# A change to a kernel

A Trainium2 kernel in raw Bass. Each change is traced through the code before it is run; then its result is given, and at the end why.

## The inputs

From the reference program:

~~~python
kernel_name = 'mk_recurrent_d1_jaxref_r8_135a6a'
_drawn_inputs = setup_inputs
def setup_inputs(seed: int=0):
    np.random.seed(seed)
    _w = jnp.asarray
    def _L0_attn_setup():
        import jax, jax.numpy as jnp
        import numpy as np
        NH = 16
        key = jax.random.key(seed)
        ks = jax.random.split(key, 5)
        B, T, D = (2, 256, 256)
        scale = 0.02
        return {'x': jax.random.normal(ks[0], (B, T, D), dtype=jnp.float32), 'Wq': jax.random.normal(ks[1], (D, D), dtype=jnp.float32) * scale, 'Wk': jax.random.normal(ks[2], (D, D), dtype=jnp.float32) * scale, 'Wv': jax.random.normal(ks[3], (D, D), dtype=jnp.float32) * scale, 'Wo': jax.random.normal(ks[4], (D, D), dtype=jnp.float32) * scale}
    _L0_attn_in = _L0_attn_setup()
    def _L0_ffn_setup():
        import jax, jax.numpy as jnp
        import numpy as np
        DIM = 256
        HID = 704
        ZERO_POINT = 128.0
        def _qlinear(x, wq, scale):
            W = (wq.astype(jnp.float32) - ZERO_POINT) * scale[:, None]
            return jnp.einsum('bsd,hd->bsh', x, W)
        key = jax.random.key(seed)
        ks = jax.random.split(key, 7)
        B, S = (4, 256)
        sg = jax.random.uniform(ks[1], (HID,)) * (0.02 / np.sqrt(DIM)) + 0.0001
        su = jax.random.uniform(ks[3], (HID,)) * (0.02 / np.sqrt(DIM)) + 0.0001
        sd = jax.random.uniform(ks[5], (DIM,)) * (0.02 / np.sqrt(HID)) + 0.0001
        return {'x': jax.random.normal(ks[0], (B, S, DIM), dtype=jnp.float32), 'wq_gate': jax.random.randint(ks[2], (HID, DIM), 0, 32, dtype=jnp.int32), 's_gate': sg, 'wq_up': jax.random.randint(ks[4], (HID, DIM), 0, 32, dtype=jnp.int32), 's_up': su, 'wq_down': jax.random.randint(ks[6], (DIM, HID), 0, 32, dtype=jnp.int32), 's_down': sd}
    _L0_ffn_in = _L0_ffn_setup()
    _d = {'L0_attn_x': _L0_attn_in['x'], 'L0_attn_Wq': _L0_attn_in['Wq'], 'L0_attn_Wk': _L0_attn_in['Wk'], 'L0_attn_Wv': _L0_attn_in['Wv'], 'L0_attn_Wo': _L0_attn_in['Wo'], 'L0_ffn_wq_gate': _L0_ffn_in['wq_gate'], 'L0_ffn_s_gate': _L0_ffn_in['s_gate'], 'L0_ffn_wq_up': _L0_ffn_in['wq_up'], 'L0_ffn_s_up': _L0_ffn_in['s_up'], 'L0_ffn_wq_down': _L0_ffn_in['wq_down'], 'L0_ffn_s_down': _L0_ffn_in['s_down']}
    _x0 = _d['L0_attn_x']
    _d['L0_attn_x'] = jax.random.normal(jax.random.fold_in(jax.random.key(seed), 1), (4, 512, 256), dtype=_x0.dtype)
    del _x0
    return _d
def setup_inputs(seed=0):
    import zlib
    import numpy as np
    out = dict(_drawn_inputs(seed))
    spreads = {}
    factors = {'L0_attn_Wq': 8.0,
     'L0_attn_Wk': 8.0,
     'L0_attn_Wv': 8.0,
     'L0_attn_Wo': 8.0,
     'L0_ffn_s_gate': 8.0,
     'L0_ffn_s_up': 8.0,
     'L0_ffn_s_down': 8.0}
    for name, (base, spread) in spreads.items():
        noise = np.random.default_rng([zlib.crc32(name.encode()), seed]).standard_normal(out[name].shape)
        drawn = base * np.exp(spread * noise) if base else spread * noise
        out[name] = jnp.asarray(drawn.astype(out[name].dtype))
    for name, factor in factors.items():
        out[name] = (out[name] * factor).astype(out[name].dtype)
    return out
~~~

## The kernel

This version passes the check below. Parts that the changes do not touch are left out, as marked.

~~~python
from contextlib import ExitStack
import concourse.bass as bass
from concourse import mybir
ALU = mybir.AluOpType
ACT = mybir.ActivationFunctionType
AX = mybir.AxisListType
F32 = mybir.dt.float32
F32R = mybir.dt.float32r
BF16 = mybir.dt.bfloat16
I32 = mybir.dt.int32
P = 128
B, T, D = 4, 512, 256
NH, HD = 16, 16
HID = 704
KD = D // P
TT = T // P
HT = -(-HID // P)
HIDP = HT * P
GH = 4
# ... lines 20 to 23 left out
ROWC = 3 * HD
KS = ROWC + 2
EPS = 1e-5
ZERO_POINT = 128.0
# ... lines 28 to 31 left out
ST, MX, BZ, RING = 0, 2, 4, 5
FILL = {
    0: [("pv", -1, 10)],
    1: [("pv", -1, 11), ("v", 0, 0), ("v", 0, 1)],
    2: [("zt", -1, 3), ("t", 1, 0), ("t", 1, 1), ("c", 0, 1)],
    3: [("pv", 0, 0), ("qk", 1, 0), ("qk", 1, 1)],
# ... lines 38 to 45 stand in the diff
    12: [("zt", 0, 1), ("c", 0, 3), ("gu", 1, 4)],
    13: [("pv", 0, 6), ("gu", 1, 5)],
    14: [("z2", 0, 0), ("gu", 1, 6)],
    15: [("pv", 0, 7), ("gu", 1, 7)],
    16: [("pv", 0, 8), ("gu", 1, 8)],
    17: [("zt", 0, 2), ("c", 1, 0), ("gu", 1, 9)],
# ... lines 52 to 58 stand in the diff
           ("gu", 0, 8), ("m", 0, 5), ("c", 0, 0), ("gu", 0, 9), ("m", 0, 6), ("m", 0, 7)])
HEAD_MIX = HEAD[6:]
def step_units(b, s):
    late = [("gu", 0, GU_HEAD + s)] if b == 0 and s < 2 else []
    return late + [(kind, b + o, n) for kind, o, n in FILL[s] if 0 <= b + o < B]
def last_hidden_step(b):
    return 1 if b else 3
# ... lines 66 to 72 stand in the diff
    if kk < 2:
        return [(2 * kk + e, 0, 0)]
    if kk < 4:
        return [(2 * (kk - 2) + e, 1, 0), (2 * (kk - 2) + e, 3, 3 * P)]
# ... lines 77 to 82 left out
def build(nc, x, wqkvT, woT, wgT, wuT, wdT, sg, su, sd, out):
    with ExitStack() as ctx:
        def sb(name, shape, dt=F32):
            return ctx.enter_context(nc.sbuf_tensor(name, shape, dt))
        def sem(name):
            return ctx.enter_context(nc.semaphore(name))
        ps = ctx.enter_context(nc.psum_tensor("ps", [P, 8, 512], F32))
# ... lines 90 to 93 left out
        xin = sb("xin", [P, TT, D])
        xr = sb("xr", [P, TT, D])
        xn = sb("xn", [P, TT, D])
# ... lines 97 to 100 left out
        woh = sb("woh", [P, KD, D], F32R)
        wol = sb("wol", [P, KD, D], F32R)
        guh = sb("guh", [P, 2, KD, HIDP], F32R)
        gul = sb("gul", [P, 2, KD, HIDP], F32R)
        wdh = sb("wdh", [P, HT, D], F32R)
        wdl = sb("wdl", [P, HT, D], F32R)
        hh = sb("hh", [P, HT, T], F32R)
        hl = sb("hl", [P, HT, T], F32R)
# ... lines 109 to 112 left out
        zh = sb("zh", [P, 2, T], F32R)
        zl = sb("zl", [P, 2, T], F32R)
        u = sb("u", [P, 2, KD, T])
        fth = sb("fth", [P, T])
        ident = sb("ident", [P, P])
# ... lines 118 to 122 left out
        rz = sb("rz", [P, 16])
        stats = sb("stats", [P, TT, 6])
        mv = sb("mv", [P, TT, 2])
        nw = sb("nw", [P, 4, TT])
# ... lines 127 to 137 stand in the diff
        qk_stored = [sem("qk_stored_q"), sem("qk_stored_k")]
        pack_loaded = [sem("pack_loaded_a"), sem("pack_loaded_b")]
        first_pack = sem("first_pack_loaded")
        c_loaded, res_loaded, out_stored = map(sem, ("c_loaded", "res_loaded", "out_stored"))
        consts, pool_step, ones_set, wl_done = map(sem, ("consts", "pool_step", "ones_set", "wl_done"))
        vt_ones, cn_zero, bz_zero = map(sem, ("vt_ones", "cn_zero", "bz_zero"))
        wh_done, guh_done, woh_done, wdh_done = map(sem, ("wh_done", "guh_done", "woh_done", "wdh_done"))
        gul_done, wol_done, wdl_done, sc_step = map(sem, ("gul_done", "wol_done", "wdl_done", "sc_step"))
        stats_done, ln_step, xn_done, xt_ready, xhi_done, xlo_done = map(
            sem, ("stats_done", "ln_step", "xn_done", "xt_ready", "xhi_done", "xlo_done"))
        qk_ready, qhi_done, qlo_done, v_ready, v_done = map(
            sem, ("qk_ready", "qhi_done", "qlo_done", "v_ready", "v_done"))
        gu_ready, tanh_done, gate_done, up_done, h_done, hhi_done, hlo_done = map(
            sem, ("gu_ready", "tanh_done", "gate_done", "up_done", "h_done", "hhi_done", "hlo_done"))
        f_ready, fth_done, u_done = map(sem, ("f_ready", "fth_done", "u_done"))
        sm_ready, max_done, cn_done, ct_ready, ct_copied = map(
            sem, ("sm_ready", "max_done", "cn_done", "ct_ready", "ct_copied"))
        st_ready, exp_done, mask_done, pv_done, z_copied = map(
# ... lines 156 to 162 stand in the diff
        raw_o = flat[:, n_qkv:n_qkv + n_o]
        raw_gu = flat[:, n_qkv + n_o:n_qkv + n_o + n_gu]
        raw_d = zbuf[:].rearrange("p a n -> p (a n)")
        xr2 = xr[:].rearrange("p (a i) d -> p a (i d)", a=2)
        first_stage = [(pt[:, 0, :], pt[:, 1, :]), (xr2[:, 0, :], xr2[:, 1, :]), (u[:, 1, 0, :], u[:, 1, 1, :]),
                       (pt[:, 2, :], hl[:, HT - 1, :].bitcast(F32))]
# ... lines 169 to 174 left out
        def _(sp):
            sp.dma_start(xin[:, 0:2, :], x[0, 0:2 * P].rearrange("(i p) d -> p i d", p=P)).then_inc(x0_loaded[0], 16)
            sp.dma_start(raw_qkv[:, 0:3 * D], wqkvT[0:P]).then_inc(wqkv_loaded, 16)
            g4 = raw_gu.bitcast(I32).rearrange("p (w k n) -> p w k n", w=2, k=KD)
            sp.dma_start(g4[:, 0], wgT.rearrange("(k p) n -> p k n", p=P)).then_inc(gu_loaded[0], 16)
# ... lines 180 to 193 stand in the diff
                sp.wait_ge(xn_done, TT * b)
                sp.dma_start(xin[:], x[b].rearrange("(i p) d -> p i d", p=P)).then_inc(x_loaded, 16)
            def load_residual(b):
                if b:
                    sp.wait_ge(out_stored, 32 * b)
                sp.dma_start(xr[:], x[b].rearrange("(i p) d -> p i d", p=P)).then_inc(res_loaded, 16)
            def store_qk(b, c):
                half, w = c // 2, c % 2
                sp.wait_ge(qlo_done, 4 * b + c + 1)
                if b >= 2:
                    sp.wait_ge(pack_loaded[half], 128 * (b - 1))
                for s in range(2):
                    sp.dma_start(qk_dram[b % 2, w, half, :, s], stage(b, c)[s]).then_inc(qk_stored[w], 16)
            def stack(b, half, w, cols=slice(0, 4), loaded=None):
                loaded = loaded or pack_loaded[half]
                sp.wait_ge(qk_stored[w], 32 * (2 * b + half + 1))
                n = 2 * b + half - 3
                if n >= 0 and w == 0:
                    sp.wait_ge(st_ready, 10 * (n + 1))
                buf, both, again = ((qp, 0, 2 * HD), (kp, HD, 0))[w]
                for r in range(2):
                    src = qk_dram[b % 2, w, half, r::2][cols]
                    sp.dma_start(buf[64 * r + both:64 * r + both + 2 * HD, place(b, half), cols].bitcast(F32),
                                 src.rearrange("a s d n -> (s d) a n")).then_inc(loaded, 16)
                    sp.dma_start(buf[64 * r + again:64 * r + again + HD, place(b, half), cols].bitcast(F32),
                                 src[:, 0].rearrange("a d n -> d a n")).then_inc(loaded, 16)
            def c_rows(b, g):
                sp.wait_ge(ct_copied, NG * b + g + 1)
                for r in range(2):
                    a = 2 * (g % 2)
# ... lines 224 to 230 stand in the diff
            store_qk(0, 0)
            store_qk(0, 1)
            stack(0, 0, 0, slice(0, 2), first_pack)
            stack(0, 0, 1, slice(0, 2), first_pack)
            stack(0, 0, 0, slice(2, 4))
            stack(0, 0, 1, slice(2, 4))
# ... lines 237 to 241 left out
            for b in range(B):
                if b + 2 < B:
# ... lines 244 to 247 left out
                if b + 1 < B:
# ... lines 249 to 267 left out
            sp.wait_ge(out_stored, 32 * B)
        @block.tensor
        def _(pe):
            def split3(dst, lh, ll, rh, rl, start, stop):
                nc.tensor.matmul(dst, lh, rh, start=start, stop=False)
                nc.tensor.matmul(dst, lh, rl, start=False, stop=False)
                return nc.tensor.matmul(dst, ll, rh, start=False, stop=stop)
            def take(unit):
                kind, b, n = BEFORE.get(unit, ("", 0, 0))
                if kind == "v":
                    pe.wait_ge(v_done, 2 * b + n + 1)
                elif kind == "t":
                    pe.wait_ge(xlo_done, KD * b + n + 1)
                elif kind == "qk":
                    pe.wait_ge(qlo_done, 4 * b + n + 1)
                elif kind == "gu" and n % 2 == 0:
                    pe.wait_ge(gate_done, HT * b + n // 2 + 1)
                elif kind == "gu":
                    pe.wait_ge(up_done, HT * b + n // 2 + 1)
                elif kind == "dn":
                    pe.wait_ge(u_done, KD * b + n + 1)
                elif kind == "c":
                    pe.wait_ge(ct_copied, NG * b + n + 1)
                elif kind == "zt":
                    pe.wait_ge(zn_done, NG * b + n + 1)
                elif kind == "z2":
# ... lines 294 to 301 stand in the diff
                if k == 0:
                    pe.wait_ge(xn_done, TT * (b + 1))
                for i in range(TT):
                    mm = nc.tensor.transpose(ps[:, bank, i * P:(i + 1) * P], xn[:, i, k * P:(k + 1) * P], ident[:])
                mm.then_inc(xt_ready, 1)
            def project_qk(b, c):
                bank = take(("qk", b, c))
# ... lines 309 to 313 left out
                col = (c % 2) * D + (c // 2) * P
                for k in range(KD):
                    mm = split3(ps[:, bank, :], wh[:, k, col:col + P], wl[:, k, col:col + P],
                                xh[:, k, :], xl[:, k, :], k == 0, k == KD - 1)
                mm.then_inc(qk_ready, 1)
            def project_v(b, n):
                bank = take(("v", b, n))
                if b == 0 and n == 0:
                    pe.wait_ge(wl_done, 2)
                for i in (2 * n, 2 * n + 1):
                    for k in range(KD):
                        rows = slice(i * P, (i + 1) * P)
                        mm = split3(ps[:, bank, (i % 2) * D:(i % 2 + 1) * D], xh[:, k, rows], xl[:, k, rows],
                                    wh[:, k, 2 * D:], wl[:, k, 2 * D:], k == 0, k == KD - 1)
                mm.then_inc(v_ready, 1)
            def gate_up(b, n):
                m, w = n // 2, n % 2
                bank = take(("gu", b, n))
                if b == 0 and m == 0:
                    pe.wait_ge(guh_done, w + 1)
                    pe.wait_ge(gul_done, w + 1)
                cols = slice(m * P, (m + 1) * P)
                for k in range(KD):
# ... lines 337 to 352 stand in the diff
                half, n = g // 2, STEPS * b + m
                if n == 0:
                    pe.wait_ge(first_pack, 128)
                elif kk == 0 and (g % 2 == 0 or n == 5):
# ... lines 357 to 366 left out
                for z in range(len(both[0])):
                    for e in range(2):
                        a, j, c = both[e][z]
                        i = TT - 1 - j
                        w, part, col = (i + 1) * P, slice(64 * e, 64 * e + ROWC), 2 * (g % 2) + a // 2
                        nc.tensor.matmul(ps[:, base + e, c:c + w], qp[part, place(b, half), col, i * P:(i + 1) * P],
                                         kp[part, place(b, half), col, 0:w], start=(z == 0), stop=False)
                for r in range(2):
                    for e in range(2):
                        part = slice(64 * e, 64 * e + 64)
                        bank = ps[:, base + e, :]
# ... lines 378 to 383 left out
                        mm = nc.tensor.matmul(dst, rows2[part, r, :], tri, start=False, stop=(r == 1))
                mm.then_inc(sm_ready, 1)
            def transpose_c(b, g):
                bank = take(("c", b, g))
                pe.wait_ge(cn_done, 2 * (NG * b + g + 1))
                nc.tensor.transpose(ps[:, bank, 0:P], cn[:], ident[:]).then_inc(ct_ready, 1)
            def scores(b, s):
# ... lines 391 to 400 left out
                for z in range(len(both[0])):
                    for e in range(2):
                        a, j, c = both[e][z]
                        part, col = slice(64 * e, 64 * e + KS), 2 * (g % 2) + a // 2
                        mm = nc.tensor.matmul(ps[:, ST + e, c:c + T - j * P],
                                              kp[part, place(b, half), col, j * P:(j + 1) * P],
                                              qp[part, place(b, half), col, j * P:], start=True, stop=True)
                mm.then_inc(st_ready, 1)
            def values(b, n):
                g, part = divmod(n, 3)
# ... lines 411 to 418 left out
                pe.wait_ge(mask_done, STEPS * b + 5 * g + PV_PAIRS[part])
                for j in PV_TILES[part]:
                    for a in range(GH):
                        k, c = SLOT_OF[a, j]
                        mm = nc.tensor.matmul(ps[32 * a:32 * a + HD + 1, BZ, j * P:], vt[:, j, GH * g + a, :],
                                              pt[:, k, c:c + T - j * P], start=(j == 0), stop=(j == 2))
                mm.then_inc(pv_done, 1)
            def transpose_z(b, g):
                bank = take(("zt", b, g))
                pe.wait_ge(z_copied, NG * b + g + 1)
                for i in range(TT):
                    mm = nc.tensor.transpose(ps[:, bank, i * P:(i + 1) * P], zs[:, i * P:(i + 1) * P], ident[:])
                mm.then_inc(zt_ready, 1)
            def transpose_back(b, half):
                bank = take(("z2", b, half))
                pe.wait_ge(zn_done, NG * b + 2 * half + 2)
# ... lines 435 to 460 stand in the diff
                elif kind == "m":
                    maxima(b, n)
                elif kind == "v":
                    project_v(b, n)
                elif kind == "t":
                    transpose_x(b, n)
                elif kind == "qk":
                    project_qk(b, n)
                elif kind == "gu":
                    gate_up(b, n)
                elif kind == "dn":
                    down(b, n)
                elif kind == "c":
                    transpose_c(b, n)
                elif kind == "zt":
                    transpose_z(b, n)
                elif kind == "z2":
# ... lines 478 to 485 stand in the diff
            for c in range(4):
                project_qk(0, c)
            for kind, b, n in HEAD_MIX:
                unit(kind, b, n)
            for b in range(B):
                for s in range(STEPS):
                    scores(b, s)
                    if STEPS * b + s + LEAD < STEPS * B:
                        maxima(*divmod(STEPS * b + s + LEAD, STEPS))
                    for kind, of, n in step_units(b, s):
                        unit(kind, of, n)
            for kind, of, n in tail_units():
                unit(kind, of, n)
        @block.scalar
        def _(act_e):
            act_e.dma_start(xin[:, 2:4, :], x[0, 2 * P:].rearrange("(i p) d -> p i d", p=P)
                            ).then_inc(x0_loaded[1], 16)
            act_e.dma_start(raw_qkv[:, 3 * D:], wqkvT[P:]).then_inc(wqkv_loaded, 16)
            def split_x(b, k):
                act_e.wait_ge(xt_ready, KD * b + k + 1)
                if k == 0 and b:
                    act_e.wait_ge(gu_ready, 2 * HT * b)
                    act_e.wait_ge(v_ready, 2 * b)
                nc.scalar.copy(xh[:, k, :], ps[:, BANK["t", b, k], :]).then_inc(xhi_done, 1)
            def chunk_hi(b, c):
# ... lines 511 to 517 left out
                if b and c == 0:
                    act_e.wait_ge(hlo_done, HT * b)
                if b and c >= 2:
                    act_e.wait_ge(qk_stored[c % 2], 32 * (2 * b + 1))
                nc.scalar.copy(stage(b, c)[0].bitcast(F32R), ps[:, BANK["qk", b, c], :]).then_inc(qhi_done, 1)
# ... lines 523 to 529 left out
            def gate_tanh(b, m):
                act_e.wait_ge(gu_ready, 2 * (HT * b + m) + 1)
                if m < 2 and b:
                    act_e.wait_ge(qk_stored[m % 2], 64 * (b + 1))
                elif m >= 2:
                    act_e.wait_ge(hlo_done, HT * b + m - 1)
                if b == 0 and m == 0:
                    act_e.wait_ge(sc_step, 1)
                nc.scalar.activation(hid[:, m % 2, 0, :], ps[:, BANK["gu", b, 2 * m], :], ACT.Tanh,
                                     scale=hsg[:, m:m + 1]).then_inc(tanh_done, 1)
            def up_copy(b, m):
                act_e.wait_ge(gu_ready, 2 * (HT * b + m) + 2)
                if b == 0 and m == 0:
                    act_e.wait_ge(sc_step, 2)
                nc.scalar.activation(hid[:, m % 2, 1, :], ps[:, BANK["gu", b, 2 * m + 1], :], ACT.Copy,
                                     scale=sgt[:, 2, m:m + 1]).then_inc(up_done, 1)
            def hidden_hi(b, m):
                act_e.wait_ge(h_done, HT * b + m + 1)
                if m == 0 and b:
                    act_e.wait_ge(f_ready, KD * b)
                nc.scalar.copy(hh[:, m, :], hid[:, m % 2, 0, :]).then_inc(hhi_done, 1)
            def ffn_tanh(b, d):
# ... lines 552 to 561 stand in the diff
                if n:
                    act_e.wait_ge(c_loaded, 32 * n)
                nc.scalar.copy(ctr[:], ps[0:32, BANK["c", b, g], 0:P]).then_inc(ct_copied, 1)
            def copy_z(b, g):
# ... lines 566 to 569 left out
                else:
                    act_e.wait_ge(wdh_done, 1)
                    act_e.wait_ge(wdl_done, 1)
                nc.scalar.copy(zs, ps[:, BZ, :]).then_inc(z_copied, 1)
            def z_hi(b, half):
                act_e.wait_ge(z2_ready, 2 * b + half + 1)
                if half == 0 and b:
                    act_e.wait_ge(o_ready, KD * b)
                nc.scalar.copy(zh[:, half, :], ps[:, BANK["z2", b, half], :]).then_inc(zhi_done, 1)
# ... lines 579 to 587 left out
            def unit(kind, b, n):
                if kind == "pv" and n % 3 == 2:
                    copy_z(b, n // 3)
                elif kind == "v":
                    copy_v(b, n)
                elif kind == "t":
                    split_x(b, n)
                elif kind == "qk":
                    chunk_hi(b, n)
                elif kind == "gu" and n % 2 == 0:
                    gate_tanh(b, n // 2)
                    if n:
                        hidden_hi(b, n // 2 - 1)
                elif kind == "gu":
                    up_copy(b, n // 2)
                elif kind == "dn":
                    ffn_tanh(b, n)
                elif kind == "c":
                    copy_c(b, n)
                elif kind == "z2":
                    z_hi(b, n)
            act_e.wait_ge(wqkv_loaded, 32)
            nc.scalar.copy(wh[:].rearrange("p k n -> p (k n)"), raw_qkv).then_inc(wh_done, 1)
            def split_gu_hi(w):
                act_e.wait_ge(gu_loaded[w], 16)
                nc.scalar.activation(guh[:, w].rearrange("p k n -> p (k n)"),
                                     raw_gu[:, w * KD * HIDP:(w + 1) * KD * HIDP].bitcast(I32), ACT.Copy,
                                     bias=-ZERO_POINT).then_inc(guh_done, 1)
# ... lines 616 to 618 left out
            split_gu_hi(1)
            for c in range(4):
                chunk_hi(0, c)
            for kind, b, n in HEAD_MIX:
# ... lines 623 to 633 stand in the diff
            for b in range(B):
                for s in range(STEPS):
                    exps(b, s)
                    if s == last_hidden_step(b):
                        hidden_hi(b, HT - 1)
                    for kind, of, n in step_units(b, s):
                        unit(kind, of, n)
            for kind, of, n in tail_units():
                unit(kind, of, n)
        @block.gpsimd
        def _(pool):
            nc.gpsimd.memset(ident[:], 0.0).then_inc(pool_step, 1)
            nc.gpsimd.memset(rows2[:], 0.0).then_inc(pool_step, 1)
            nc.gpsimd.memset(tri2[:, 0, :], NEG).then_inc(pool_step, 1)
            nc.gpsimd.memset(tri2[:, 1, 0:64], 0.0).then_inc(pool_step, 1)
            nc.gpsimd.memset(tri2[:, 1, 64:P], NEG).then_inc(pool_step, 1)
            nc.gpsimd.memset(u[0:8].rearrange("p a k n -> p (a k n)")[:, 0:3 * T], 1.0).then_inc(ones_set, 1)
            pool.wait_ge(pool_step, 5)
            nc.gpsimd.affine_select(out=ident[:], in_=ident[:], compare_op=ALU.not_equal, fill=1.0, base=0,
                                    pattern=[[-1, P]], channel_multiplier=1).then_inc(consts, 1)
            diag = [(rows2[:, 0, 0:64], tri2[:, 0, 0:64]), (rows2[:, 1, 64:P], tri2[:, 1, 64:P])]
            for one, low in diag:
                nc.gpsimd.affine_select(out=one, in_=one, compare_op=ALU.not_equal, fill=1.0, base=0,
                                        pattern=[[-1, 64]], channel_multiplier=1).then_inc(pool_step, 1)
                nc.gpsimd.affine_select(out=low, in_=low, compare_op=ALU.is_gt, fill=0.0, base=64,
                                        pattern=[[1, 64]], channel_multiplier=-1).then_inc(pool_step, 1)
            pool.wait_ge(pool_step, 9)
            for n, (one, low) in enumerate(diag):
                nc.gpsimd.affine_select(out=one, in_=one, compare_op=ALU.not_equal, fill=1.0, base=-64,
                                        pattern=[[-1, 64]], channel_multiplier=1).then_inc(pool_step, 1)
                nc.gpsimd.affine_select(out=low[0:64], in_=low[0:64], compare_op=ALU.is_gt, fill=0.0, base=0,
# ... lines 665 to 670 stand in the diff
                pool.wait_ge(up_done, HT * b + m + 1)
                nc.gpsimd.tensor_tensor(a, a, hid[:, m % 2, 1, :], ALU.mult).then_inc(h_done, 1)
            def hidden_lo(b, m):
                pool.wait_ge(hhi_done, HT * b + m + 1)
                if b == 0 and m == HT - 1:
# ... lines 676 to 681 stand in the diff
                both = pt[:, 2 * kk:2 * kk + 2, :]
                if kk < 2:
                    parts = [both[:, :, 0:P]]
                elif kk < 4:
# ... lines 686 to 688 left out
                for diag in parts:
                    mm = nc.gpsimd.affine_select(out=diag, in_=diag, compare_op=ALU.is_ge, fill=0.0, base=0,
                                                 pattern=[[0, diag.shape[1]], [1, P]], channel_multiplier=-1)
                mm.then_inc(mask_done, 1)
            def unit(kind, b, n):
                if kind == "gu" and n % 2:
# ... lines 695 to 700 stand in the diff
                for s in range(STEPS):
                    mask(b, s)
                    if s == last_hidden_step(b):
# ... lines 704 to 709 stand in the diff
            nc.vector.memset(cn[:], 0.0).then_inc(cn_zero, 1)
            nc.vector.memset(ps[:, BZ, :], 0.0).then_inc(bz_zero, 1)
            def statistics(b, i):
                if b == 0:
                    dve.wait_ge(x0_loaded[i // 2], 16)
                elif i == 0:
                    dve.wait_ge(x_loaded, 16 * b)
# ... lines 717 to 724 left out
            def variance(b):
# ... lines 726 to 728 left out
                ln(nc.vector.tensor_scalar(v, mv[:, :, 1], EPS, None, ALU.add))
            def first_root():
                ln(nc.vector.tensor_scalar(nwi[:, 0, :], v.bitcast(I32), 1, None, ALU.logical_shift_right))
                ln(nc.vector.tensor_scalar(y.bitcast(I32), nwi[:, 0, :], -1.0, MAGIC, ALU.mult, ALU.add))
# ... lines 733 to 736 left out
            def normalise(b, i):
                if i == 0 and b:
                    dve.wait_ge(xt_ready, KD * b)
                nc.vector.tensor_scalar(xn[:, i, :], xin[:, i, :], mv[:, i, 0:1], nw[:, 1, i:i + 1],
                                        ALU.subtract, ALU.mult).then_inc(xn_done, 1)
            def split_x(b, k):
                dve.wait_ge(xhi_done, KD * b + k + 1)
                nc.vector.tensor_tensor(xl[:, k, :], ps[:, BANK["t", b, k], :], xh[:, k, :].bitcast(F32),
                                        ALU.subtract).then_inc(xlo_done, 1)
            def chunk_lo(b, c):
# ... lines 747 to 750 left out
                nc.vector.tensor_tensor(lo.bitcast(F32R), ps[:, BANK["qk", b, c], :], hi,
                                        ALU.subtract).then_inc(qlo_done, 1)
            def gate(b, m):
                a = hid[:, m % 2, 0, :]
                dve.wait_ge(tanh_done, HT * b + m + 1)
                nc.vector.scalar_tensor_tensor(a, a, 1.0, ps[:, BANK["gu", b, 2 * m], :], ALU.add, ALU.mult
                                               ).then_inc(gate_done, 1)
            def maxima(b, m):
# ... lines 759 to 766 left out
                if kk < 2:
                    mm = nc.vector.tensor_reduce(mg[:, :, kk, 3], both, AX.X, ALU.max, negate=True)
                elif kk < 4:
                    nc.vector.tensor_reduce(mg[:, :, kk - 2, 2], both[:, :, 0:3 * P], AX.X, ALU.max, negate=True)
                    mm = nc.vector.tensor_reduce(mg[:, :, kk - 2, 0], both[:, :, 3 * P:], AX.X, ALU.max, negate=True)
                else:
                    mm = nc.vector.tensor_reduce(mg[:, :, :, 1], both.rearrange("p e (a n) -> p e a n", a=2),
                                                 AX.X, ALU.max, negate=True)
                mm.then_inc(max_done, 1)
                if kk == 4:
                    shift(b, g)
            def shift(b, g):
# ... lines 779 to 788 left out
                nc.vector.tensor_tensor(parts[:, :, 1, :], mg, parts[:, :, 0, :], ALU.subtract).then_inc(cn_done, 1)
            def norm_z(b, g):
                n = NG * b + g
                dve.wait_ge(zt_ready, n + 1)
                src = ps[:, BANK["zt", b, g], :].rearrange("p (i a e) -> p i a e", i=TT, a=GH)
# ... lines 794 to 801 left out
                nc.vector.tensor_tensor(dst, src[:, :, :, 0:HD],
                                        r4.rearrange("p i (a o) -> p i a o", o=1).to_broadcast([P, TT, GH, HD]),
                                        ALU.mult).then_inc(zn_done, 1)
            def z_lo(b, half):
                dve.wait_ge(zhi_done, 2 * b + half + 1)
                nc.vector.tensor_tensor(zl[:, half, :], ps[:, BANK["z2", b, half], :], zh[:, half, :].bitcast(F32),
                                        ALU.subtract).then_inc(zlo_done, 1)
            def gate_f(b, d):
                dve.wait_ge(fth_done, KD * b + d + 1)
# ... lines 811 to 831 stand in the diff
                elif kind == "m":
                    maxima(b, n)
                elif kind == "qk":
                    chunk_lo(b, n)
                elif kind == "gu" and n % 2 == 0:
                    gate(b, n // 2)
                elif kind == "dn":
                    gate_f(b, n)
                elif kind == "zt":
                    norm_z(b, n)
                elif kind == "z2":
# ... lines 843 to 849 stand in the diff
            variance(0)
            first_root()
            for _ in range(NEWTON):
                newton()
# ... lines 854 to 857 left out
            def split_qkv_lo(cols):
                nc.vector.tensor_tensor(wl[:, :, cols], raw3[:, :, cols], wh[:, :, cols].bitcast(F32),
                                        ALU.subtract).then_inc(wl_done, 1)
            split_qkv_lo(slice(0, 2 * D))
            def split_gu_lo(w):
                dve.wait_ge(guh_done, w + 1)
                nc.vector.scalar_tensor_tensor(gul[:, w].rearrange("p k n -> p (k n)"),
                                               raw_gu[:, w * KD * HIDP:(w + 1) * KD * HIDP].bitcast(I32), -ZERO_POINT,
                                               guh[:, w].rearrange("p k n -> p (k n)").bitcast(F32),
                                               ALU.add, ALU.subtract).then_inc(gul_done, 1)
            for k in range(KD):
                split_x(0, k)
            split_qkv_lo(slice(2 * D, 3 * D))
            split_gu_lo(0)
# ... lines 872 to 882 stand in the diff
            statistics(1, 2)
            statistics(1, 3)
            chunk_lo(0, 3)
            for kind, b, n in HEAD_MIX:
                unit(kind, b, n)
                if (kind, n) == ("gu", 0):
                    variance(1)
                    first_root()
                if kind == "gu" and 1 <= n < 1 + NEWTON:
# ... lines 892 to 905 stand in the diff
                for s in range(STEPS):
                    if STEPS * b + s + LEAD < STEPS * B:
                        maxima(*divmod(STEPS * b + s + LEAD, STEPS))
                    for kind, of, n in step_units(b, s):
                        unit(kind, of, n)
                    if b + 2 < B:
# ... lines 912 to 920 left out
            for kind, of, n in tail_units():
                unit(kind, of, n)
# ... lines 923 to 946 left out
~~~

## The check

Each version is built for the chip and then run in the instruction-level simulator with its race detector on. The run must end, and the outputs must be finite and agree with the reference within bounds. A version can fail by a data race, a semaphore race, a deadlock, NaN or inf, wrong values, a read of memory that it has not written, or a refusal by the build. The simulator fills memory that was never written with NaN and refuses most reads of bytes that still belong to an earlier tile. The race detector takes semaphore waits and drains, with what follows from them, as order. Queue order serves between TensorE's matmuls and transposes, except in the row-tile case below; on another engine it does not order a compute instruction's write after an earlier compute instruction's read, whatever the distance. It also counts as data races, when nothing orders them, two engines on one PSUM bank and 32-partition quadrant, reads included; two matmuls from different row tiles of one tiling mode into one bank and quadrant; and two Pool instructions in which different Q7 cores both read or both write the same 16 partitions, the cores being counted from each operand's start partition. A wait on an engine's compute instruction covers its earlier compute instructions. Most reads of SBUF or PSUM bytes last written under another tensor's name are refused, padding included.

## Change 1, to the kernel above

~~~diff
--- before.py
+++ after.py
@@ -38,8 +38,8 @@
     4: [("z2", -1, 1), ("dn", 0, 0)],
     5: [("pv", 0, 1), ("qk", 1, 2), ("o", -1, 0)],
     6: [("pv", 0, 2), ("qk", 1, 3), ("o", -1, 1)],
-    7: [("zt", 0, 0), ("c", 0, 2), ("dn", 0, 1)],
-    8: [("pv", 0, 3), ("y", -1, 0), ("y", -1, 1), ("gu", 1, 0)],
+    7: [("zt", 0, 0), ("c", 0, 2), ("dn", 0, 1), ("r", -1, 0)],
+    8: [("pv", 0, 3), ("r", -1, 1), ("gu", 1, 0)],
     9: [("gu", 1, 1)],
     10: [("pv", 0, 4), ("gu", 1, 2)],
     11: [("pv", 0, 5), ("gu", 1, 3)],
@@ -52,7 +52,7 @@
     18: [("pv", 0, 9), ("gu", 1, 10)],
     19: [("gu", 1, 11)],
 }
-TAIL = [("pv", 0, 10), ("pv", 0, 11), ("zt", 0, 3), ("z2", 0, 1), ("o", 0, 0), ("o", 0, 1), ("y", 0, 0), ("y", 0, 1)]
+TAIL = [("pv", 0, 10), ("pv", 0, 11), ("zt", 0, 3), ("z2", 0, 1), ("o", 0, 0), ("r", 0, 0), ("o", 0, 1), ("r", 0, 1)]
 GU_HEAD = 10
 HEAD = ([("t", 0, 0), ("t", 0, 1)] + [("qk", 0, c) for c in range(4)] + [("gu", 0, n) for n in range(5)]
         + [("m", 0, 0), ("m", 0, 1), ("gu", 0, 5), ("m", 0, 2), ("gu", 0, 6), ("m", 0, 3), ("gu", 0, 7), ("m", 0, 4),
@@ -66,7 +66,7 @@
 def tail_units():
     return [(kind, B - 1 + o, n) for kind, o, n in TAIL]
 IN_RING = [u for u in HEAD + [u for b in range(B) for s in range(STEPS) for u in step_units(b, s)] + tail_units()
-           if u[0] not in ("pv", "m")]
+           if u[0] not in ("pv", "m", "r")]
 BANK = {u: RING + n % 3 for n, u in enumerate(IN_RING)}
 BEFORE = {u: IN_RING[n - 3] for n, u in enumerate(IN_RING) if n >= 3}
 def pair_blocks(kk, e):
@@ -127,11 +127,10 @@
         nwi = sb("nwi", [P, 2, TT], I32)
         sgt = sb("sgt", [P, 3, HT])
         hsg = sb("hsg", [P, HT])
-        sdt = sb("sdt", [P, KD])
-        hsd = sb("hsd", [P, KD])
+        sdb = sb("sdb", [P, D])
         qk_dram = nc.dram_tensor("qk_scratch", [2, 2, 2, 8, 2, HD, T], F32, kind="Internal").ap()
-        x_loaded, wqkv_loaded, wo_loaded, wd_loaded = map(
-            sem, ("x_loaded", "wqkv_loaded", "wo_loaded", "wd_loaded"))
+        x_loaded, wqkv_loaded, wo_loaded, wd_loaded, wd_scaled = map(
+            sem, ("x_loaded", "wqkv_loaded", "wo_loaded", "wd_loaded", "wd_scaled"))
         x0_loaded = [sem("x0_loaded_a"), sem("x0_loaded_b")]
         gu_loaded = [sem("g_loaded"), sem("u_loaded")]
         sc_loaded, kp_ones = map(sem, ("sc_loaded", "kp_ones"))
@@ -156,7 +155,7 @@
             sem, ("st_ready", "exp_done", "mask_done", "pv_done", "z_copied"))
         zt_ready, rz_done, zn_done, z2_ready, zhi_done, zlo_done = map(
             sem, ("zt_ready", "rz_done", "zn_done", "z2_ready", "zhi_done", "zlo_done"))
-        o_ready, fin_done, y_ready, out_done = map(sem, ("o_ready", "fin_done", "y_ready", "out_done"))
+        o_ready, fin_done, out_done, last_out_done = map(sem, ("o_ready", "fin_done", "out_done", "last_out_done"))
         flat = pt[:].rearrange("p s n -> p (s n)")
         n_qkv, n_o, n_gu = KD * 3 * D, KD * D, 2 * KD * HIDP
         raw_qkv = flat[:, 0:n_qkv]
@@ -180,14 +179,13 @@
             sp.dma_start(g4[:, 1], wuT.rearrange("(k p) n -> p k n", p=P)).then_inc(gu_loaded[1], 16)
             sp.dma_start(sgt[:, 0, :], sg).then_inc(sc_loaded, 16)
             sp.dma_start(sgt[:, 1, :], su).then_inc(sc_loaded, 16)
-            for k in range(KD):
-                sp.dma_start(sdt[:, k:k + 1], sd[k * P:(k + 1) * P].rearrange("(p o) -> p o", o=1)).then_inc(sc_loaded, 16)
             sp.wait_ge(ones_set, 1)
             for r in range(2):
                 sp.dma_start(kp[64 * r + ROWC:64 * r + KS].rearrange("p s a n -> p (s a n)").bitcast(F32),
                              u[0:8].rearrange("p a k n -> p (a k n)")[:, 0:3 * T]).then_inc(kp_ones, 16)
             sp.dma_start(raw_d.bitcast(I32).rearrange("p (m n) -> p m n", m=HT),
                          wdT.rearrange("(m p) n -> p m n", p=P)).then_inc(wd_loaded, 16)
+            sp.dma_start(sdb[:], sd.partition_broadcast(P)).then_inc(wd_loaded, 16)
             sp.dma_start(raw_o.rearrange("p (k n) -> p k n", k=KD),
                          woT.rearrange("(k p) n -> p k n", p=P)).then_inc(wo_loaded, 16)
             def load_x(b):
@@ -224,7 +222,10 @@
                     sp.dma_start(qp[64 * r + ROWC:64 * r + KS, place(b, g // 2), a:a + 2, :].bitcast(F32),
                                  ctr[16 * r:16 * r + 16, :].bitcast(F32)).then_inc(c_loaded, 16)
             def store_out(b, n):
-                sp.wait_ge(out_done, 2 * b + n + 1)
+                if (b, n) == (B - 1, 1):
+                    sp.wait_ge(last_out_done, 1)
+                else:
+                    sp.wait_ge(out_done, 2 * b + n + 1)
                 sp.dma_start(out[b].rearrange("(i p) d -> p i d", p=P)[:, 2 * n:2 * n + 2, :],
                              xr[:, 2 * n:2 * n + 2, :]).then_inc(out_stored, 16)
             load_x(1)
@@ -294,8 +295,6 @@
                     pe.wait_ge(zlo_done, 2 * b + n + 1)
                 elif kind == "o":
                     pe.wait_ge(fin_done, KD * b + n + 1)
-                elif kind == "y":
-                    pe.wait_ge(out_done, 2 * b + n + 1)
                 return BANK[unit]
             def transpose_x(b, k):
                 bank = take(("t", b, k))
@@ -337,16 +336,17 @@
                     mm = split3(ps[:, bank, :], guh[:, w, k, cols], gul[:, w, k, cols],
                                 xh[:, k, :], xl[:, k, :], k == 0, k == KD - 1)
                 mm.then_inc(gu_ready, 1)
-            def down(b, d):
-                bank = take(("dn", b, d))
+            def down(b, n):
+                bank = take(("dn", b, n))
                 pe.wait_ge(hlo_done, HT * (b + 1))
                 if b == 0:
                     pe.wait_ge(wdh_done, 1)
                     pe.wait_ge(wdl_done, 1)
-                cols = slice(d * P, (d + 1) * P)
-                for m in range(HT):
-                    mm = split3(ps[:, bank, :], wdh[:, m, cols], wdl[:, m, cols], hh[:, m, :], hl[:, m, :],
-                                m == 0, m == HT - 1)
+                for i in (2 * n, 2 * n + 1):
+                    rows = slice(i * P, (i + 1) * P)
+                    for m in range(HT):
+                        mm = split3(ps[:, bank, (i % 2) * D:(i % 2 + 1) * D], hh[:, m, rows], hl[:, m, rows],
+                                    wdh[:, m, :], wdl[:, m, :], m == 0, m == HT - 1)
                 mm.then_inc(f_ready, 1)
             def maxima(b, m):
                 g, kk = divmod(m, 5)
@@ -435,26 +435,19 @@
                 for i in range(TT):
                     mm = nc.tensor.transpose(ps[:, bank, i * P:(i + 1) * P], zn[:, i, half * P:(half + 1) * P], ident[:])
                 mm.then_inc(z2_ready, 1)
-            def project_out(b, d):
-                bank = take(("o", b, d))
-                if d == 0:
+            def project_out(b, n):
+                bank = take(("o", b, n))
+                if n == 0:
                     pe.wait_ge(zlo_done, 2 * (b + 1))
                     if b == 0:
                         pe.wait_ge(woh_done, 1)
                         pe.wait_ge(wol_done, 1)
-                cols = slice(d * P, (d + 1) * P)
-                for k in range(KD):
-                    mm = split3(ps[:, bank, :], woh[:, k, cols], wol[:, k, cols], zh[:, k, :], zl[:, k, :],
-                                k == 0, k == KD - 1)
+                for i in (2 * n, 2 * n + 1):
+                    rows = slice(i * P, (i + 1) * P)
+                    for k in range(KD):
+                        mm = split3(ps[:, bank, (i % 2) * D:(i % 2 + 1) * D], zh[:, k, rows], zl[:, k, rows],
+                                    woh[:, k, :], wol[:, k, :], k == 0, k == KD - 1)
                 mm.then_inc(o_ready, 1)
-            def transpose_y(b, n):
-                bank = take(("y", b, n))
-                pe.wait_ge(fin_done, KD * (b + 1))
-                for i in (2 * n, 2 * n + 1):
-                    for d in range(KD):
-                        at = (i % 2) * D + d * P
-                        mm = nc.tensor.transpose(ps[:, bank, at:at + P], u[:, b % 2, d, i * P:(i + 1) * P], ident[:])
-                mm.then_inc(y_ready, 1)
             def unit(kind, b, n):
                 if kind == "pv":
                     values(b, n)
@@ -478,8 +471,6 @@
                     transpose_back(b, n)
                 elif kind == "o":
                     project_out(b, n)
-                else:
-                    transpose_y(b, n)
             pe.wait_ge(consts, 1)
             for k in range(KD):
                 transpose_x(0, k)
@@ -552,10 +543,7 @@
                 act_e.wait_ge(f_ready, KD * b + d + 1)
                 if d or b:
                     act_e.wait_ge(u_done, KD * b + d)
-                if b == 0 and d == 0:
-                    act_e.wait_ge(sc_step, 3)
-                nc.scalar.activation(fth[:], ps[:, BANK["dn", b, d], :], ACT.Tanh, scale=hsd[:, d:d + 1]
-                                     ).then_inc(fth_done, 1)
+                nc.scalar.activation(fth[:], ps[:, BANK["dn", b, d], :], ACT.Tanh, scale=0.5).then_inc(fth_done, 1)
             def copy_c(b, g):
                 n = NG * b + g
                 act_e.wait_ge(ct_ready, n + 1)
@@ -623,11 +611,11 @@
                 unit(kind, b, n)
                 if (kind, n) == ("gu", 2):
                     act_e.wait_ge(wo_loaded, 16)
-                    nc.scalar.copy(woh[:].rearrange("p k n -> p (k n)"), raw_o).then_inc(woh_done, 1)
+                    nc.scalar.activation(woh[:].rearrange("p k n -> p (k n)"), raw_o, ACT.Copy, scale=0.5
+                                         ).then_inc(woh_done, 1)
                 if (kind, n) == ("gu", 3):
-                    act_e.wait_ge(wd_loaded, 16)
-                    nc.scalar.activation(wdh[:].rearrange("p m n -> p (m n)"), raw_d.bitcast(I32), ACT.Copy,
-                                         bias=-ZERO_POINT).then_inc(wdh_done, 1)
+                    act_e.wait_ge(wd_scaled, 1)
+                    nc.scalar.copy(wdh[:].rearrange("p m n -> p (m n)"), raw_d).then_inc(wdh_done, 1)
             act_e.wait_ge(wl_done, 2)
             act_e.wait_ge(gul_done, 2)
             act_e.wait_ge(wol_done, 1)
@@ -665,6 +653,12 @@
                                         pattern=[[1, 64]], channel_multiplier=-1).then_inc(pool_step, 1)
             pool.wait_ge(pool_step, 13)
             nc.gpsimd.nop().then_inc(consts, 1)
+            pool.wait_ge(wd_loaded, 32)
+            nc.gpsimd.tensor_scalar(raw_d, raw_d.bitcast(I32), -ZERO_POINT, None, ALU.add).then_inc(pool_step, 1)
+            pool.wait_ge(pool_step, 14)
+            raw_d3 = raw_d.rearrange("p (m n) -> p m n", m=HT)
+            nc.gpsimd.tensor_tensor(raw_d3, raw_d3, sdb[:].rearrange("p (o n) -> p o n", o=1).to_broadcast([P, HT, D]),
+                                    ALU.mult).then_inc(wd_scaled, 1)
             def hidden(b, m):
                 a = hid[:, m % 2, 0, :]
                 pool.wait_ge(gate_done, HT * b + m + 1)
@@ -676,6 +670,14 @@
                     pool.wait_ge(qk_stored[1], 64)
                 nc.gpsimd.tensor_tensor(hl[:, m, :], hid[:, m % 2, 0, :], hh[:, m, :].bitcast(F32),
                                         ALU.subtract).then_inc(hlo_done, 1)
+            def residual(b, n):
+                if (b, n) == (B - 1, 1):
+                    return
+                pool.wait_ge(fin_done, KD * b + n + 1)
+                if n == 0:
+                    pool.wait_ge(res_loaded, 16 * (b + 1))
+                part = xr[:, 2 * n:2 * n + 2, :].rearrange("p i d -> p (i d)")
+                nc.gpsimd.tensor_tensor(part, u[:, b % 2, n, :], part, ALU.add).then_inc(out_done, 1)
             def mask(b, s):
                 kk = s % 5
                 pool.wait_ge(exp_done, STEPS * b + s + 1)
@@ -695,6 +697,8 @@
                     hidden(b, n // 2)
                 elif kind == "gu" and n:
                     hidden_lo(b, n // 2 - 1)
+                elif kind == "r":
+                    residual(b, n)
             for kind, b, n in HEAD_MIX:
                 unit(kind, b, n)
             for b in range(B):
@@ -704,6 +708,8 @@
                         hidden_lo(b, HT - 1)
                     for kind, of, n in step_units(b, s):
                         unit(kind, of, n)
+            for kind, of, n in tail_units():
+                unit(kind, of, n)
         @block.vector
         def _(dve):
             nc.vector.memset(vt[:, :, :, HD:HD + 1], 1.0).then_inc(vt_ones, 1)
@@ -811,21 +817,20 @@
                 if d == 0 and b == 0:
                     dve.wait_ge(kp_ones, 32)
                 if d == 0 and b >= 2:
-                    dve.wait_ge(y_ready, 2 * (b - 1))
+                    dve.wait_ge(out_done, 2 * (b - 1))
                 nc.vector.scalar_tensor_tensor(u[:, b % 2, d, :], fth[:], 1.0, ps[:, BANK["dn", b, d], :],
                                                ALU.add, ALU.mult).then_inc(u_done, 1)
-            def finish(b, d):
-                dve.wait_ge(o_ready, KD * b + d + 1)
-                ud = u[:, b % 2, d, :]
-                nc.vector.scalar_tensor_tensor(ud, ps[:, BANK["o", b, d], :], hsd[:, d:d + 1], ud,
-                                               ALU.mult, ALU.mult).then_inc(fin_done, 1)
+            def finish(b, n):
+                dve.wait_ge(o_ready, KD * b + n + 1)
+                un = u[:, b % 2, n, :]
+                nc.vector.tensor_tensor(un, ps[:, BANK["o", b, n], :], un, ALU.mult).then_inc(fin_done, 1)
             def residual(b, n):
-                dve.wait_ge(y_ready, 2 * b + n + 1)
-                if n == 0:
-                    dve.wait_ge(res_loaded, 16 * (b + 1))
-                part = xr[:, 2 * n:2 * n + 2, :]
-                nc.vector.tensor_tensor(part, ps[:, BANK["y", b, n], :].rearrange("p (i d) -> p i d", i=2), part,
-                                        ALU.add).then_inc(out_done, 1)
+                if (b, n) != (B - 1, 1):
+                    return
+                dve.wait_ge(fin_done, KD * b + n + 1)
+                dve.wait_ge(res_loaded, 16 * (b + 1))
+                part = xr[:, 2 * n:2 * n + 2, :].rearrange("p i d -> p (i d)")
+                nc.vector.tensor_tensor(part, u[:, b % 2, n, :], part, ALU.add).then_inc(last_out_done, 1)
             def unit(kind, b, n):
                 if kind == "t":
                     split_x(b, n)
@@ -843,7 +848,7 @@
                     z_lo(b, n)
                 elif kind == "o":
                     finish(b, n)
-                elif kind == "y":
+                elif kind == "r":
                     residual(b, n)
             for i in range(TT):
                 statistics(0, i)
@@ -872,11 +877,10 @@
             chunk_lo(0, 0)
             split_gu_lo(1)
             chunk_lo(0, 1)
-            dve.wait_ge(sc_loaded, 64)
+            dve.wait_ge(sc_loaded, 32)
             nc.vector.tensor_scalar(hsg[:], sgt[:, 0, :], 0.5, None, ALU.mult).then_inc(sc_step, 1)
             dve.wait_ge(sc_step, 1)
             nc.vector.tensor_tensor(sgt[:, 2, :], hsg[:], sgt[:, 1, :], ALU.mult).then_inc(sc_step, 1)
-            nc.vector.tensor_scalar(hsd[:], sdt[:], 0.5, None, ALU.mult).then_inc(sc_step, 1)
             statistics(1, 0)
             statistics(1, 1)
             chunk_lo(0, 2)
@@ -892,14 +896,14 @@
                     newton()
                 if (kind, n) == ("gu", 3):
                     dve.wait_ge(woh_done, 1)
-                    nc.vector.tensor_tensor(wol[:].rearrange("p k n -> p (k n)"), raw_o,
-                                            woh[:].rearrange("p k n -> p (k n)").bitcast(F32),
-                                            ALU.subtract).then_inc(wol_done, 1)
+                    nc.vector.scalar_tensor_tensor(wol[:].rearrange("p k n -> p (k n)"), raw_o, 0.5,
+                                                   woh[:].rearrange("p k n -> p (k n)").bitcast(F32),
+                                                   ALU.mult, ALU.subtract).then_inc(wol_done, 1)
                 if (kind, n) == ("gu", 4):
                     dve.wait_ge(wdh_done, 1)
-                    nc.vector.scalar_tensor_tensor(wdl[:].rearrange("p m n -> p (m n)"), raw_d.bitcast(I32),
-                                                   -ZERO_POINT, wdh[:].rearrange("p m n -> p (m n)").bitcast(F32),
-                                                   ALU.add, ALU.subtract).then_inc(wdl_done, 1)
+                    nc.vector.tensor_tensor(wdl[:].rearrange("p m n -> p (m n)"), raw_d,
+                                            wdh[:].rearrange("p m n -> p (m n)").bitcast(F32),
+                                            ALU.subtract).then_inc(wdl_done, 1)
             for i in range(TT):
                 normalise(1, i)
             for b in range(B):
~~~

### Trace

1. Diff in order.
 - FILL and TAIL: `y` units become `r` units. `r` is excluded from IN_RING, so BANK and BEFORE are recomputed.
 - Buffers: `sdt` and `hsd` go, `sdb` [128,256] comes.
 - Semaphores: `wd_scaled` and `last_out_done` are added, `y_ready` is removed.
 - SP: the sdt loads go, an sdb load is added on `wd_loaded`, and the last `store_out` waits on `last_out_done`.
 - PE: `down` and `project_out` swap operands so that tokens sit on partitions; `transpose_y` is gone.
 - ACT: tanh scale 0.5, woh halved, wdh copied after `wd_scaled`.
 - Pool: dequantises raw_d, gains `residual` and tail units.
 - DVE: new waits in `gate_f`, new `finish`, `residual` for the last part only, `sc_loaded` 32, new wol and wdl.

2. Algebra. Formerly u = (1+tanh(0.5·sd·f))·f, then times 0.5·sd·o. Now raw_d carries (w−128)·sd, so f is already scaled, tanh takes 0.5, and woh+wol carry 0.5·Wo. `finish` multiplies, giving o·f·(1+tanh(f/2))/2, the same value. wol is (raw_o·0.5) − woh, the exact residue of the halved weight. wdl is raw_d − wdh after scaling. Consistent.

3. Layout. `down(b,n)` for n=0 runs i=0,1: lhsT hh[:,m,0:128], rhs wdh[:,m,:] of 256 columns, into columns 0..255, then 256..511. The second half of the batch, n=1, runs i=2,3 with the same columns. Thus u[:,b%2,n,:] holds tokens of tiles 2n and 2n+1, 512 elements, and `xr[:, 2 * n:2 * n + 2, :]` flattened is also 512 in the same (i,d) order. Does start=True for the second i harm the first? By the Trainium skill's page "PSUM — Partial Sum Buffer", it clears written bits of the whole bank but not data; the first i's chain of 18 matmuls (6 for project_out) is already complete. Nothing adds to it later, so the data stands. Output is 256 fp32 columns, within one bank.

4. Scaled weights. Who writes sdb first? SP's `sp.dma_start(sdb[:], sd.partition_broadcast(P)).then_inc(wd_loaded, 16)`, after raw_d's DMA on the same semaphore. Could 16 be met by mixed increments? Pool waits 32, the full sum of both DMAs, so both have landed. The old ACT wait of 16 is removed. Pool's `tensor_scalar` reads raw_d as I32 and writes the same bytes as fp32, element for element, and increments pool_step to 14. The counts are 5, +4 = 9, +4 = 13, then 14, and `pool.wait_ge(pool_step, 14)` orders the read-after-write. The multiply uses sdb broadcast over m: [128,6,256] against 6·256 = 1536 elements. All 128 partitions are used by every operand, so each Q7 core keeps its own 16. All operands are SBUF, legal on Pool.

5. Readers of raw_d. ACT waits `wd_scaled` 1 before wdh; DVE waits `wdh_done` 1, which implies wd_scaled, before wdl. Later reuse of zbuf: `copy_z` prints waits on wdh_done and wdl_done before writing zs. Does the early Pool wait close a cycle? SP's only preceding wait is `ones_set`, which Pool increments before waiting, and raw_d's load has no other condition. No cycle.

6. Scales. sg and su now give 2·16 = 32, matching `dve.wait_ge(sc_loaded, 32)`. sc_step now ends at 2; printed waits ask for 1 and 2, and the wait for 3 went with hsd.

7. Ring. With y removed, each unit's bank is still n%3 and `take` waits on the unit three earlier; `dn` waits u_done, `o` waits fin_done. `r` never calls take. For o(3,1) in the tail the sequence is zt(3,3), z2(3,1), o(3,0), o(3,1), so BEFORE is zt(3,3), released by zn_done 16, which DVE issues earlier. The removed fin_done and out_done waits of y guarded only y's banks and input.

8. DVE self-dependence: `finish` reads u that `gate_f` wrote on DVE. Is it ordered? For b=3, ring units after dn(3,1) at step 7 are zt(3,1), c(3,3) at step 12 and z2(3,0) at step 14. z2(3,0) takes with BEFORE = dn(3,1), so PE waits u_done 8 before o(3,0); o_ready then carries that to DVE. Earlier batches have more ring units between, since o comes in the next batch.

9. Residual on Pool. It waits `fin_done` KD·b+n+1: 1, 2 for b=0; 5, 6 for b=2; 7 for (3,0). At n=0 it also waits res_loaded 16(b+1), and n=1 follows that same wait. It reads u and xr, writes xr, out_done +1. out_done ends at 7, by Pool alone; stores wait 1..7, and (3,1) uses last_out_done. DVE for (3,1) waits fin_done 8 and res_loaded 64 and touches xr[:,2:4], disjoint from Pool's xr[:,0:2]. `load_residual` waits out_stored 32·b, so xr is not overwritten before its stores.

10. Reuse of u. gate_f(2,0) waits out_done 2, meaning r(0,0) and r(0,1) have read u[:,0]; gate_f(3,0) waits 4, covering r(1,·). For b=0 kp_ones stays, for b=1 the buffer is first used by gate_f. The wait sits at d=0 and covers both d. Since out_done follows fin_done, finish's write is covered as well.

11. Deadlock through Pool's position. gate_f(2,0) at step 4 of b=2 needs r(0,1), at step 8 of b=1 on Pool. Pool first needs mask(1,8), thus exps(1,8) and scores(1,8), all before DVE's step 4 of b=2 in program order. SP's placement of store_out is in left-out lines. The old y sat on PE after scores(b,8) in the same step; the new dependency adds exps and mask of step 8, which use st_ready and pt slots. For step 8 of b=1, no printed line makes these depend on an output store. Pool now runs tail_units, doing r(3,0) once fin_done is 7; r(3,1) returns at once.

12. Space. sdb adds 1024 bytes less 16. The printed tensors plus those implied (among them qp and kp at 24 KiB each, pt 20 KiB, hid 8 KiB) come to about 204 KiB of roughly 208; several declarations are left out, so the exact total cannot be formed. A refusal is a residual risk, unsupported by a printed figure.

13. Weighing. No fault is established. The riskiest new access is Pool's in-place read and write of xr with u, closed by fin_done, res_loaded and, for reuse, `dve.wait_ge(out_done, 2 * (b - 1))`. A pass is the forecast, with SBUF room and unseen SP order as the remaining doubt.

Verdict before the run: it passes the check (chance of passing: 85 in 100).

### Result

The version passed the check. It also gave the right result on a Trainium2 chip.

## Why change 1 passed

A near version failed with a semaphore race:

~~~text
SemaphoreRace: DVE (I-4539) increments semaphore 173:out_done from 7 to 8 and is not ordered after SP (I-289)'s wait for it >= 7, which can be met by Pool (I-3834) (incremented it to 7) and also by this update: on hardware the wait may pass after either.
~~~

From that version to this one:

~~~diff
--- before.py
+++ after.py
@@ -156,5 +156,5 @@
         zt_ready, rz_done, zn_done, z2_ready, zhi_done, zlo_done = map(
             sem, ("zt_ready", "rz_done", "zn_done", "z2_ready", "zhi_done", "zlo_done"))
-        o_ready, fin_done, out_done = map(sem, ("o_ready", "fin_done", "out_done"))
+        o_ready, fin_done, out_done, last_out_done = map(sem, ("o_ready", "fin_done", "out_done", "last_out_done"))
         flat = pt[:].rearrange("p s n -> p (s n)")
         n_qkv, n_o, n_gu = KD * 3 * D, KD * D, 2 * KD * HIDP
@@ -223,5 +223,8 @@
                                  ctr[16 * r:16 * r + 16, :].bitcast(F32)).then_inc(c_loaded, 16)
             def store_out(b, n):
-                sp.wait_ge(out_done, 2 * b + n + 1)
+                if (b, n) == (B - 1, 1):
+                    sp.wait_ge(last_out_done, 1)
+                else:
+                    sp.wait_ge(out_done, 2 * b + n + 1)
                 sp.dma_start(out[b].rearrange("(i p) d -> p i d", p=P)[:, 2 * n:2 * n + 2, :],
                              xr[:, 2 * n:2 * n + 2, :]).then_inc(out_stored, 16)
@@ -828,5 +831,5 @@
                 dve.wait_ge(res_loaded, 16 * (b + 1))
                 part = xr[:, 2 * n:2 * n + 2, :].rearrange("p i d -> p (i d)")
-                nc.vector.tensor_tensor(part, u[:, b % 2, n, :], part, ALU.add).then_inc(out_done, 1)
+                nc.vector.tensor_tensor(part, u[:, b % 2, n, :], part, ALU.add).then_inc(last_out_done, 1)
             def unit(kind, b, n):
                 if kind == "t":
~~~

The fragile place is the last batch, where the residual add is split: Pool does part (3,0), DVE does part (3,1). Both wait only on `fin_done` and `res_loaded`; neither waits for the other, so their increments may come in either order.

In the near version both incremented `out_done`. SP's wait for 7 fits `2 * b + n + 1` at (3,0), the store of `xr[:, 0:2, :]`. With six counted, either Pool's add or DVE's could supply the seventh, and DVE's says nothing of the rows Pool writes. The message names exactly this: Pool reaches 7, DVE goes from 7 to 8, and DVE's update is not ordered after SP's wait. The message points to the rule: a wait must not be satisfiable by an increment that can stand in for one that it counts and is ordered neither after the wait nor after the increments that it counts.

Here DVE ends with `.then_inc(last_out_done, 1)`, and `store_out` waits `sp.wait_ge(last_out_done, 1)` for (3,1). Pool alone raises `out_done`, to 7, so each count names one part. The waits for 2 and 4 in `gate_f`, which replace `y_ready` before `u` is reused, mean Pool's adds in either version, since DVE's residual add comes later in its own queue. The passing version ran right on the chip; the near version on a chip: not run.

The trace in hindsight. Step 10 is false where it says that for b=1 the buffer is first used by `gate_f`, but `first_stage` names `u[:, 1, 0, :]` and `u[:, 1, 1, :]` for staging, and Pool's memset of ones over `[:, 0:3 * T]` reaches `u[0:8, 1, 0, :]`. The diff touches neither of these uses nor the wait of `gate_f` for b=1, so the forecast did not suffer. Step 9 decided it: "out_done ends at 7, by Pool alone" recounts as two parts for each of three batches plus (3,0), and it notes that (3,1) uses `last_out_done`. It does not spell out what a shared count would have done. Step 8 recounts too: three ring units before z2(3,0) is dn(3,1), with `u_done` 8. Step 5 on `zs` reusing zbuf, step 11 on store placement and the total in step 12 rested on left-out lines. The pass settles that the build found room and that the order SP runs in did not deadlock in the simulator; the chip run gave the right result.

To carry over. When work that raises one counting semaphore is split between two engines, check for each wait whether either engine's increment could supply the awaited count; where either could and nothing orders the two, a shared count short of the full sum does not identify which part is done.
